# Ordering the expert-weight split in the SBUF weight ring against the split pieces' stores to DRAM

A Trainium2 kernel in raw Bass, reviewed for correctness before it was run.

## The reference

~~~python
import numpy as np
import jax
import jax.numpy as jnp
def _softmax(x, axis=-1):
    return jax.nn.softmax(x, axis=axis)
def _gelu(x):
    return jax.nn.gelu(x, approximate=True)
def _silu(x):
    return jax.nn.silu(x)
def _sigmoid(x):
    return jax.nn.sigmoid(x)
def _layernorm(x, axis=-1, eps=1e-05):
    m = jnp.mean(x, axis=axis, keepdims=True)
    v = jnp.var(x, axis=axis, keepdims=True)
    return (x - m) / jnp.sqrt(v + eps)
def _scatter_add(tgt, idx, src, axis=0):
    return tgt.at[idx].add(src)
def _segment_sum(src, seg, n):
    return jax.ops.segment_sum(src, seg, n)
kernel_name = 'mk_prb_d1_jaxref_r4_bec89c'
def setup_inputs(seed: int=0):
    np.random.seed(seed)
    _w = jnp.asarray
    def _L0_attn_setup():
        import math
        import jax, jax.numpy as jnp
        import numpy as np
        HID = 256
        H = 8
        D = HID // H
        CHUNK = 12
        PAST = 13 - 1
        FUT = 0
        CTX = CHUNK + PAST + FUT
        SOFTCAP = 50.0
        Q_SCALE = D ** (-0.5) / math.log(2)
        K_SCALE = math.log(1.0 + math.e) / math.log(2)
        def _extract_block_context(x, num_blocks):
            xp = jnp.pad(x, ((0, 0), (PAST, FUT + CHUNK - 1), (0, 0), (0, 0)))
            idx = jnp.arange(num_blocks)[:, None] * CHUNK + jnp.arange(CTX)[None, :]
            return xp[:, idx]
        def _rel_shift(x):
            B, Hh, nb, bs, pos_len = x.shape
            x = jnp.pad(x, ((0, 0), (0, 0), (0, 0), (0, 0), (0, CTX + 1 - pos_len)))
            x = x.reshape(B, Hh, nb, bs * (CTX + 1))[..., :bs * CTX]
            return x.reshape(B, Hh, nb, bs, CTX)
        key = jax.random.key(seed)
        ks = jax.random.split(key, 8)
        B, S = (4, 1536)
        P = CTX + 1
        std = HID ** (-0.5)
        return {'hidden_states': jax.random.normal(ks[0], (B, S, HID), jnp.float32), 'position_embeddings': jax.random.normal(ks[1], (P, HID), jnp.float32), 'Wq': jax.random.normal(ks[2], (HID, HID), jnp.float32) * std, 'Wk': jax.random.normal(ks[3], (HID, HID), jnp.float32) * std, 'Wv': jax.random.normal(ks[4], (HID, HID), jnp.float32) * std, 'Wpost': jax.random.normal(ks[5], (HID, HID), jnp.float32) * std, 'Wrel': jax.random.normal(ks[6], (HID, HID), jnp.float32) * std, 'per_dim_scale': jnp.zeros((D,), jnp.float32)}
    _L0_attn_in = _L0_attn_setup()
    def _L0_ffn_setup():
        import jax, jax.numpy as jnp
        import numpy as np
        DIM = 256
        HID = 704
        E = 8
        TOP_K = 2
        EPS = 1e-06
        def _rmsnorm(x, w):
            var = jnp.mean(jnp.square(x), axis=-1, keepdims=True)
            return x * jax.lax.rsqrt(var + EPS) * w
        key = jax.random.key(seed)
        ks = jax.random.split(key, 5)
        x = jax.random.normal(ks[0], (4, 512, DIM), dtype=jnp.float32)
        norm_weight = jnp.ones((DIM,), dtype=jnp.float32)
        router_weight = jax.random.normal(ks[1], (E, DIM), dtype=jnp.float32) * 0.02
        gate_up_weight = jax.random.normal(ks[2], (E, 2 * HID, DIM), dtype=jnp.float32) * (0.02 / np.sqrt(E))
        down_weight = jax.random.normal(ks[3], (E, DIM, HID), dtype=jnp.float32) * (0.02 / np.sqrt(E))
        residual_alpha = jnp.float32(1.0)
        return {'x': x, 'norm_weight': norm_weight, 'router_weight': router_weight, 'gate_up_weight': gate_up_weight, 'down_weight': down_weight, 'residual_alpha': residual_alpha}
    _L0_ffn_in = _L0_ffn_setup()
    _d = {'L0_attn_hidden_states': _L0_attn_in['hidden_states'], 'L0_attn_position_embeddings': _L0_attn_in['position_embeddings'], 'L0_attn_Wq': _L0_attn_in['Wq'], 'L0_attn_Wk': _L0_attn_in['Wk'], 'L0_attn_Wv': _L0_attn_in['Wv'], 'L0_attn_Wpost': _L0_attn_in['Wpost'], 'L0_attn_Wrel': _L0_attn_in['Wrel'], 'L0_attn_per_dim_scale': _L0_attn_in['per_dim_scale'], 'L0_ffn_norm_weight': _L0_ffn_in['norm_weight'], 'L0_ffn_router_weight': _L0_ffn_in['router_weight'], 'L0_ffn_gate_up_weight': _L0_ffn_in['gate_up_weight'], 'L0_ffn_down_weight': _L0_ffn_in['down_weight'], 'L0_ffn_residual_alpha': _L0_ffn_in['residual_alpha']}
    _x0 = _d['L0_attn_hidden_states']
    _d['L0_attn_hidden_states'] = jax.random.normal(jax.random.fold_in(jax.random.key(seed), 1), (1, 4096, 256), dtype=_x0.dtype)
    del _x0
    return _d
def reference(L0_attn_hidden_states, L0_attn_position_embeddings, L0_attn_Wq, L0_attn_Wk, L0_attn_Wv, L0_attn_Wpost, L0_attn_Wrel, L0_attn_per_dim_scale, L0_ffn_norm_weight, L0_ffn_router_weight, L0_ffn_gate_up_weight, L0_ffn_down_weight, L0_ffn_residual_alpha):
    def _L0_attn_ref(hidden_states, position_embeddings, Wq, Wk, Wv, Wpost, Wrel, per_dim_scale):
        import math
        import jax, jax.numpy as jnp
        import numpy as np
        HID = 256
        H = 8
        D = HID // H
        CHUNK = 12
        PAST = 13 - 1
        FUT = 0
        CTX = CHUNK + PAST + FUT
        SOFTCAP = 50.0
        Q_SCALE = D ** (-0.5) / math.log(2)
        K_SCALE = math.log(1.0 + math.e) / math.log(2)
        def _extract_block_context(x, num_blocks):
            xp = jnp.pad(x, ((0, 0), (PAST, FUT + CHUNK - 1), (0, 0), (0, 0)))
            idx = jnp.arange(num_blocks)[:, None] * CHUNK + jnp.arange(CTX)[None, :]
            return xp[:, idx]
        def _rel_shift(x):
            B, Hh, nb, bs, pos_len = x.shape
            x = jnp.pad(x, ((0, 0), (0, 0), (0, 0), (0, 0), (0, CTX + 1 - pos_len)))
            x = x.reshape(B, Hh, nb, bs * (CTX + 1))[..., :bs * CTX]
            return x.reshape(B, Hh, nb, bs, CTX)
        B, S, _ = hidden_states.shape
        nb = (S + CHUNK - 1) // CHUNK
        pad = nb * CHUNK - S
        q = (hidden_states @ Wq.T).reshape(B, S, H, D)
        k = (hidden_states @ Wk.T).reshape(B, S, H, D)
        v = (hidden_states @ Wv.T).reshape(B, S, H, D)
        q = q * (Q_SCALE * jax.nn.softplus(per_dim_scale))
        k = k * K_SCALE
        q_blocked = jnp.pad(q, ((0, 0), (0, pad), (0, 0), (0, 0))).reshape(B, nb, CHUNK, H, D)
        k_ctx = _extract_block_context(k, nb)
        v_ctx = _extract_block_context(v, nb)
        matrix_ac = jnp.einsum('bnchd,bnkhd->bhnck', q_blocked, k_ctx)
        rel_k = (position_embeddings @ Wrel.T).reshape(-1, H, D)
        matrix_bd = jnp.einsum('bnchd,phd->bhncp', q_blocked, rel_k)
        matrix_bd = _rel_shift(matrix_bd)
        logits = matrix_ac + matrix_bd
        logits = jnp.tanh(logits / SOFTCAP) * SOFTCAP
        attn = jax.nn.softmax(logits, axis=-1)
        out = jnp.einsum('bhnck,bnkhd->bnchd', attn, v_ctx)
        out = out.reshape(B, nb * CHUNK, H * D)[:, :S]
        return out @ Wpost.T
    def _L0_ffn_ref(x, norm_weight, router_weight, gate_up_weight, down_weight, residual_alpha):
        import jax, jax.numpy as jnp
        import numpy as np
        DIM = 256
        HID = 704
        E = 8
        TOP_K = 2
        EPS = 1e-06
        def _rmsnorm(x, w):
            var = jnp.mean(jnp.square(x), axis=-1, keepdims=True)
            return x * jax.lax.rsqrt(var + EPS) * w
        normed = _rmsnorm(x, norm_weight)
        logits = jnp.einsum('bsd,ed->bse', normed, router_weight)
        probs = jax.nn.softmax(logits, axis=-1)
        topk_w, topk_idx = jax.lax.top_k(probs, TOP_K)
        topk_w = topk_w / jnp.sum(topk_w, axis=-1, keepdims=True)
        combine = jnp.sum(jax.nn.one_hot(topk_idx, E, dtype=normed.dtype) * topk_w[..., None], axis=-2)
        moe_out = jnp.zeros_like(x)
        for e in range(E):
            gu = jnp.einsum('bsd,hd->bsh', normed, gate_up_weight[e])
            gate, up = (gu[..., :HID], gu[..., HID:])
            hidden = jax.nn.silu(gate) * up
            out_e = jnp.einsum('bsh,dh->bsd', hidden, down_weight[e])
            moe_out = moe_out + combine[..., e, None] * out_e
        alpha = jnp.clip(residual_alpha, -0.5, 2.0)
        return x + alpha * moe_out
    x = L0_attn_hidden_states
    xn = _layernorm(x, axis=-1)
    x = x + _L0_attn_ref(xn, L0_attn_position_embeddings, L0_attn_Wq, L0_attn_Wk, L0_attn_Wv, L0_attn_Wpost, L0_attn_Wrel, L0_attn_per_dim_scale) + _L0_ffn_ref(xn, L0_ffn_norm_weight, L0_ffn_router_weight, L0_ffn_gate_up_weight, L0_ffn_down_weight, L0_ffn_residual_alpha)
    return x
_drawn_inputs = setup_inputs
def setup_inputs(seed=0):
    import zlib
    import numpy as np
    out = dict(_drawn_inputs(seed))
    spreads = {'L0_attn_per_dim_scale': (0.0, 0.363), 'L0_ffn_norm_weight': (1.0, 0.6)}
    factors = {'L0_ffn_router_weight': 8.0, 'L0_ffn_gate_up_weight': 8.0, 'L0_ffn_down_weight': 8.0}
    for name, (base, spread) in spreads.items():
        noise = np.random.default_rng([zlib.crc32(name.encode()), seed]).standard_normal(out[name].shape)
        drawn = base * np.exp(spread * noise) if base else spread * noise
        out[name] = jnp.asarray(drawn.astype(out[name].dtype))
    for name, factor in factors.items():
        out[name] = (out[name] * factor).astype(out[name].dtype)
    return out
~~~

## The kernel before

This version failed with a data race:

~~~text
RaceCondition: Single-core race (core 0)
WRITE(w_ring_64) without proper synchronization with prior op READ(w_ring_64) that updates s_wst0 to 16, but this WRITE only waited on s_wst0 >= 0. The prior op is SDMA packets on SWDGE queue 0 (qPoolDynamic) engines 0,1,2,3,4,5,6,7,8,9,10,11,12,13,14,15 (#0 on engine 0).
Prior Instruction I-847 :  PL DMACopy wait:S[s_spl]>=1 out=[dt.float32@w_split_set+7798784:[[4352, 256], [1, 1], [1, 1088]]] in=[dt.float32@w_ring_64_set+8704:[[26112, 128], [4352, 2], [1, 1088]]] queue=qPoolDynamic mode=Copy oob_is_err=True cce_op=AluOpType.bypass single_packet=False ant_dge_precooked=False  update:S[s_wst0]+=16
Current Instruction I-2072 : ACT Activation wait:S[s_raw0]>=32 out=[dt.float32r@w_ring_64_set+8704:[[26112, 128], [1, 1088]]] in=[dt.float32@raw_65_set:[[4352, 128], [1, 1088]], 0, 1, 0] func=ActivationFunctionType.Copy  update:S[s_hi]++1
~~~

Parts that the change does not touch are left out, as marked.

~~~python
from contextlib import ExitStack
import numpy as np
import concourse.bass as bass
from concourse import mybir
ALU = mybir.AluOpType
ACT = mybir.ActivationFunctionType
F32 = mybir.dt.float32
F32R = mybir.dt.float32r
I32 = mybir.dt.int32
AX_X = mybir.AxisListType.X
P = 128
T, D = 4096, 256
KD = D // P
H, DH = 8, 32
HM = 5
HC = P // DH
CHUNK, PAST = 12, 12
CTX = CHUNK + PAST
NPOS = CTX + 1
SOFTCAP = 50.0
Q_SCALE = DH ** -0.5 / np.log(2.0)
K_SCALE = np.log(1.0 + np.e) / np.log(2.0)
LN_EPS, RMS_EPS = 1e-5, 1e-6
GB = 9
GQ = GB * CHUNK
GK = GQ + PAST
NWIN = 3
NG = -(-(-(-T // CHUNK)) // GB)
LASTT = T - (NG - 1) * GQ
NODD, NEVEN = GB // 2, GB - GB // 2
HK = GK // 2
ORDER = list(range(-1, GB, 2)) + list(range(0, GB, 2))
HV = DH + 1
E, HID = 8, 704
TT = T // P
NB = (2 * T + E * (P - 1)) // P
NB_MIN = 2 * T // P
HALF = HID // 2
HCH = -(-HID // P)
HIDP = HCH * P
GU_COLS = KD * 2 * HID
WC = GU_COLS + HCH * D
NRING = 3
HI, LO = 0, 1
PASSES = ((HI, HI), (HI, LO), (LO, HI))
REST = HID - (HCH - 1) * P
NPC = 4
PC = WC // NPC
NST = 4
NXG = 5
DX = D + 4
NXW = 7
LPE = 2 * NPC
PCS = 2 * NPC
TB = 8
NSTEP = 5
OOB = 2 * T
ALPHA_LO, ALPHA_HI = -0.5, 2.0
C_TRI, C_ONE, C_IOTA = 0, P, 2 * P
C_MASK = 3 * P
C_TOK = C_MASK + GQ
C_OOB = C_TOK + TT
C_BLK = C_OOB + 1
C_EXP = C_BLK + NB
C_REP = C_EXP + E
NC = C_REP + GK
C_ID = NC
C_IN = C_ID + P
C_OUT = C_IN + GK
def constants():
    c = np.zeros((P, C_OUT + GK), np.float32)
    p = np.arange(P)
    c[:, C_ID:C_ID + P] = np.eye(P)
    c[:, C_TRI:C_TRI + P] = p[:, None] < p[None, :]
    c[:, C_ONE:C_ONE + P] = 1.0
    c[:, C_IOTA:C_IOTA + P] = p[None, :]
    blk = np.repeat(ORDER, CHUNK)
    before = blk[PAST:][None, :] - blk[:, None]
    c[:GK, C_MASK:C_MASK + GQ] = (before >= 0) & (before <= 1)
    c[:, C_TOK:C_TOK + TT] = P * np.arange(TT)[None, :] + p[:, None] + 1
    c[:, C_OOB] = OOB + 1 + p
    c[:, C_BLK:C_BLK + NB] = P * np.arange(NB)[None, :]
    c[:, C_EXP:C_EXP + E] = np.arange(E)[None, :]
    row = (blk + 1) * CHUNK + np.tile(np.arange(CHUNK), GB + 1)
    c[row, C_IN + np.arange(GK)] = 1.0
    c[np.arange(GK), C_OUT + np.roll(row, -PAST)] = 1.0
    key = np.arange(GK)
    c[:, C_REP:C_REP + GK] = (p % DH)[:, None] == (key // HK * CHUNK + key % CHUNK)[None, :]
    return c
def program(nc, x, pos_t, wq, wk, wv, wpost, wrel, dim_scale, norm_w, router_t, w_raw, alpha, const_d,
            xn_d, bd_d, w_split, out):
    with ExitStack() as ctx:
        cursor = [-(-nc.sbuf_base // 32) * 32]
        def sb(name, shape, dt=F32, at=None):
            n = 4 * int(np.prod(shape[1:]))
            if at is None:
                at = cursor[0]
                cursor[0] += -(-n // 32) * 32
            return nc.alloc_sbuf_tensor_at(name, shape, dt, offset=at)
        def sem(name):
            return ctx.enter_context(nc.semaphore(name))
        psum = ctx.enter_context(nc.psum_tensor("psum", [P, 8, 512], F32))
        const = sb("const", [P, NC])
        att_w = sb("att_w", [P, 2, KD, D])
        WQ, WK = range(2)
        vp_w = sb("vp_w", [P, 2, 2, KD, D], F32R)
        WV, WP = range(2)
# ... lines 108 to 139 left out
        def tile8(i):
            return spare[:, i, :].rearrange("p (t e) -> p t e", e=E)
        sizes = dict(win=(NWIN + 1) * D, xnT=2 * KD * GK, qT=4 * KD * GQ, kT=4 * KD * GK, bd=2 * H * NPOS,
                     shb=2 * H * CTX, rep=2 * H * DH, relT=2 * KD * GQ, v1=5 * H * HV, ex=2 * H * GQ, xw=NXW * D, o=D, res=2 * D)
# ... lines 144 to 211 left out
        s_spl = sem("s_spl")
        s_wst = [sem(f"s_wst{i}") for i in range(PCS)]
        s_w = sem("s_w")
        s_st = sem("s_st")
        s_rt = sem("s_rt")
        s_sq = sem("s_sq")
        s_xn = sem("s_xn")
        s_xnd = sem("s_xnd")
        s_ra = sem("s_ra")
        s_xnst = [sem(f"s_xnst{i}") for i in range(5)]
        s_sst = sem("s_sst")
        s_nt = sem("s_nt")
        s_nte = sem("s_nte")
        s_lg = sem("s_lg")
        s_ea = sem("s_ea")
        s_cnt = sem("s_cnt")
        s_oh = sem("s_oh")
        s_inv = sem("s_inv")
        s_tab = sem("s_tab")
        s_rel = sem("s_rel")
        s_qs = sem("s_qs")
        s_ini = sem("s_ini")
        s_win = [sem(f"s_win{i}") for i in range(NWIN + 1)]
        s_xr = [sem(f"s_xr{i}") for i in range(NXW)]
        s_xs = sem("s_xs")
        s_nb = sem("s_nb")
        s_rb = sem("s_rb")
        s_rtw = sem("s_rtw")
        s_stok = sem("s_stok")
        s_t = sem("s_t")
        s_te = sem("s_te")
        s_q = sem("s_q")
        s_k = sem("s_k")
        s_v = sem("s_v")
        s_qe = sem("s_qe")
        s_ke = sem("s_ke")
        s_ve = sem("s_ve")
        s_bd = sem("s_bd")
        s_bde = sem("s_bde")
        s_bdw = [sem(f"s_bdw{i}") for i in range(2)]
        s_band = [sem(f"s_band{i}") for i in range(2)]
        s_s = sem("s_s")
        s_th = sem("s_th")
        s_ex = sem("s_ex")
        s_mk = sem("s_mk")
        s_mkd = sem("s_mkd")
        s_pv = sem("s_pv")
        s_rc = sem("s_rc")
        s_rep = sem("s_rep")
        s_rt2 = sem("s_rt2")
        s_rte = sem("s_rte")
        s_o = sem("s_o")
        s_ot = sem("s_ot")
        s_ote = sem("s_ote")
        s_po = sem("s_po")
        s_r2 = sem("s_r2")
        s_out = [sem(f"s_out{i}") for i in range(2)]
        s_g = [sem(f"s_g{i}") for i in range(NXG)]
        s_xt = sem("s_xt")
        s_xte = sem("s_xte")
        s_xtl = sem("s_xtl")
        s_gt = sem("s_gt")
        s_up = sem("s_up")
        s_sg = sem("s_sg")
        s_h = sem("s_h")
        s_ht = sem("s_ht")
        s_hta = sem("s_hta")
        s_htb = sem("s_htb")
        s_htl = sem("s_htl")
        s_dn = sem("s_dn")
        s_y = sem("s_y")
        s_sc = sem("s_sc")
        TPS = 4
        S_R = TT // TPS + 1
        S_HOT = S_R + 5
        S_OH = S_R + 11
        NBAT = 2 * TT // TB
        XCH = TT // 4
        X0 = XCH // 2
        PARTS = [(0, X0), (X0, XCH)] + [(i * XCH, (i + 1) * XCH) for i in range(1, TT // XCH)]
        def window(g):
            return g % NWIN if g < NG - 1 else NWIN
        def tokens(g):
            return min((g + 1) * GQ, T) - g * GQ
        def stores(g, b):
            return sum(i % 2 == b for i in range(g + 1))
        def piece(n):
            return E - 1 - n // NPC, slice(n % NPC * PC, (n % NPC + 1) * PC)
        def split_slot(e):
            return e if e < NRING else 1 if e >= E - 2 else e % 2
        def split_stores(n):
            return sum(piece(m)[0] >= NRING for m in range(n % PCS, n, PCS))
        NSPL = E * NPC
        CHUNKS = [(0, X0), (X0, XCH), (XCH, 2 * XCH), (2 * XCH, TT)]
        XND = XCH
        def normalised(eng, t):
            if t < XND:
                eng.wait_ge(s_xn, t + 1)
            else:
                eng.wait_ge(s_xnd, t - XND + 1)
        def logit_tiles(s):
            return range(TPS * (s - 1), TPS * s) if 1 <= s and TPS * s <= TT else range(0)
        def late_tiles(s):
            return range(XCH, 2 * XCH) if s == 1 else range(2 * XCH + 4 * (s - 3), 2 * XCH + 4 * (s - 2)) if 3 <= s <= 6 else ()
        def pieces(s):
            n = s - 3
            return range(n, n + 1) if 0 <= n < NSPL else range(0)
        def x_bank(b):
            return {0: 4, 1: 5}.get(b, 7)
        def tile_rows(dram, i):
            first, last = PARTS[i]
            return dram[first * P:last * P, 0:D].rearrange("(t p) d -> p t d", p=P)
        def near_rows(g):
            t0 = g * GQ - PAST if g else 0
            end, rows = g * GQ + GQ, []
            while t0 < end:
                n = min(end, (t0 // P + 1) * P) - t0
                rows.append((t0 // P, t0 % P, t0 - (g * GQ - PAST), n))
                t0 += n
            return rows
        def windows(g):
            return sum(len(near_rows(i)) if i < NWIN else 1 for i in range(g + 1) if window(i) == window(g))
        def stage(eng, blocks, b, work):
            if 0 <= b < NB_MIN:
                work(b)
            elif NB_MIN <= b < NB:
                with eng.If(blocks > b):
                    work(b)
        block = ctx.enter_context(nc.Block())
        @block.sync
        def _(sp):
            def load_part(i):
                first, last = PARTS[i]
                sp.dma_start(x_all[:, first:last, :], tile_rows(x, i)).then_inc(s_x[i], 16)
            load_part(0)
            for i in range(HC):
                sp.dma_start(q_scale[DH * i:DH * (i + 1), 1:2], dim_scale).then_inc(s_dim, 16)
            sp.dma_start(turns_raw[:, :], const_d[:, C_ID:C_OUT + GK]).then_inc(s_tr, 16)
            sp.dma_start(const[:, :], const_d[:, 0:NC]).then_inc(s_const, 16)
            load_part(1)
            for i, w in enumerate((wq, wk)):
                sp.dma_start(att_w[:, i, :, :], w.rearrange("(k p) e -> p k e", p=P)).then_inc(s_attw, 16)
            for i, w in enumerate((wv, wpost)):
                sp.dma_start(vp_raw[:, i, :, :], w.rearrange("(k p) e -> p k e", p=P)).then_inc(s_vpw, 16)
            load_part(2)
            sp.dma_start(pos_s[:, :, :], pos_t.rearrange("(k p) e -> p k e", p=P)).then_inc(s_rb, 16)
            sp.dma_start(wrel_s, wrel.rearrange("(k p) e -> p k e", p=P)).then_inc(s_rb, 16)
            sp.dma_start(rt_w[:, 0, :, :], router_t.rearrange("(k p) e -> p k e", p=P)).then_inc(s_small, 16)
            for k in range(KD):
                sp.dma_start(nwp[:, k:k + 1], norm_w[:, k * P:(k + 1) * P].rearrange("a p -> p a")).then_inc(s_small, 16)
            sp.dma_start(al[:, 0:1], alpha.to_broadcast([P, 1])).then_inc(s_small, 16)
            sp.wait_ge(s_ini, 6)
            for g in range(NWIN):
                for tile, first, row, n in near_rows(g):
                    sp.wait_ge(s_xn, tile + 1)
                    sp.dma_start(win[row:row + n, window(g), :], xn_all[first:first + n, tile, :]).then_inc(
                        s_win[window(g)], 16)
            for i in range(3, len(PARTS)):
                load_part(i)
            def rows_stored(done, g):
                for i, (first, last) in enumerate(PARTS):
                    if max(g * GQ - PAST, 0) < last * P and (g + 1) * GQ > first * P:
                        sp.wait_ge(done[i], 16)
            def load_window(g):
                b = window(g)
                if b < NWIN:
                    sp.wait_ge(s_t, g - NWIN + 1)
                    sp.wait_ge(s_xs, g - NWIN + 1)
                rows_stored(s_xnst, g)
                sp.dma_start(win[0:PAST + tokens(g), b, :],
                             xn_d[g * GQ - PAST:g * GQ + tokens(g), 0:D]).then_inc(s_win[b], 16)
            def load_x(g):
                if g >= NXW:
                    sp.wait_ge(s_r2, g - NXW + 1)
                sp.dma_start(xw[PAST:PAST + tokens(g), g % NXW, :], x[g * GQ:g * GQ + tokens(g), :]).then_inc(
                    s_xr[g % NXW], 16)
            def flat_out(g):
                sp.wait_ge(s_bde, g + 1)
                sp.dma_start(bd_d[g], bd[0:GQ, g % 2, :, :].rearrange("q n h -> q (n h)")).then_inc(s_bdw[g % 2], 16)
            def shift_in(g):
                b = g % 2
# ... lines 393 to 402 left out
            def load_expert(e, i):
                sp.wait_ge(s_w, 1 + 16 * ((e - NRING) * LPE + i))
                half, cols = i // NPC, slice(i % NPC * PC, (i % NPC + 1) * PC)
                sp.dma_start(w_ring[:, e % NRING, half, cols].bitcast(F32), w_split[e, :, half, cols]).then_inc(s_w, 16)
            load_x(0)
# ... lines 408 to 422 left out
            sp.wait_ge(s_tab, 7)
            for i in range(PCS):
                sp.wait_ge(s_wst[i], 16 * split_stores(NSPL + i))
            for e in range(NRING, E):
                done = sp.value_load(first_blk[0:1, e - 2:e - 1], min_val=1, max_val=NB)
# ... lines 428 to 434 left out
        def _(pool):
# ... lines 436 to 440 left out
            def split(n):
                e, cols = piece(n)
                hi, lo = w_ring[:, split_slot(e), HI, cols], w_ring[:, split_slot(e), LO, cols]
                pool.wait_ge(s_hi, n + 1)
                pool.tensor_tensor(lo, raw[:, n % NST, :], hi.bitcast(F32), ALU.subtract).then_inc(s_spl, 1)
                if e >= NRING:
                    pool.wait_ge(s_spl, n + 1)
                    pool.dma_start(w_split[e, :, :, cols], w_ring[:, split_slot(e), :, cols].bitcast(F32)).then_inc(
                        s_wst[n % PCS], 16)
            def gather(b):
                if b >= NXG:
                    pool.wait_ge(s_h, b - NXG + 1)
                pool.indirect_dma_start(
                    out=xg[:, b % NXG, :], out_offset=None, in_=xn_d,
                    in_offset=bass.IndirectOffsetOnAxis(ap=gat_i[:, b:b + 1], axis=0),
                    bounds_check=T - 1, oob_is_err=False).then_inc(s_g[b % NXG], 16)
            pool.memset(win[:, 0, :], 0.0).then_inc(s_ini, 1)
            pool.memset(win[:, NWIN, :], 0.0).then_inc(s_ini, 1)
            pool.memset(v1[:, :, :, DH:HV], 1.0).then_inc(s_ini, 1)
            pool.memset(o_sb[:, :, :], 0.0).then_inc(s_ini, 1)
            pool.memset(spread[:, :, :, :], 0.0).then_inc(s_ini, 1)
            pool.memset(xw[:, :, :], 0.0).then_inc(s_ini, 1)
            pool.wait_ge(s_vph, 1)
            pool.tensor_tensor(vp_w[:, LO, :, :, :], vp_raw[:, :, :, :], vp_w[:, HI, :, :, :].bitcast(F32),
                               ALU.subtract).then_inc(s_vpl, 1)
            for s in range(NG + 3):
                if s == NG - 1:
                    pool.wait_ge(s_tab, 7)
                    for i in range(len(PARTS)):
                        pool.wait_ge(s_xnst[i], 16)
                    pool.wait_ge(s_sst, 16)
                    pool.wait_ge(s_rel, 1)
                if s >= NG - 1:
                    gather(s - (NG - 1))
                if s < NG:
                    add_x(s)
                if 0 <= s - 3 < NG:
                    g = s - 3
                    pool.wait_ge(s_ex, g + 1)
                    pool.tensor_tensor(ex[0:GK, g % 2, 0:HM, :], ex[0:GK, g % 2, 0:HM, :],
                                       mask.rearrange("p (a n) -> p a n", a=1).to_broadcast([GK, HM, GQ]),
                                       ALU.mult).then_inc(s_mk, 1)
                for n in pieces(s):
                    split(n)
            def scatter(b):
                pool.wait_ge(s_y, b + 1)
                pool.wait_ge(s_sc, 16 * b)
                pool.indirect_dma_start(
                    out=out, out_offset=bass.IndirectOffsetOnAxis(ap=sca_i[:, b:b + 1], axis=0),
                    in_=y[:, b % 2, :], in_offset=None, bounds_check=T - 1, oob_is_err=False,
                    compute_op=ALU.add).then_inc(s_sc, 16)
            for b in range(4, NXG):
                gather(b)
            blocks = pool.value_load(in_use[0:1, 0:1], min_val=NB_MIN, max_val=NB)
            for i in range(2):
                pool.wait_ge(s_out[i], 16 * stores(NG - 1, i))
            for b in range(NB):
                stage(pool, blocks, b + NXG, gather)
                stage(pool, blocks, b, scatter)
            total = pool.value_load(in_use[0:1, 1:2], min_val=16 * NB_MIN, max_val=16 * NB)
            pool.wait_ge(s_sc, total)
        @block.scalar
        def _(act):
            act.wait_ge(s_qs, 1)
            act.activation(q_scale[:, 3:4], q_scale[:, 2:3], ACT.Exp, scale=-1.0).then_inc(s_ea, 1)
            act.wait_ge(s_qs, 2)
            act.activation(q_scale[:, 5:6], q_scale[:, 4:5], ACT.Ln).then_inc(s_ea, 1)
            def deviation(i):
                first, last = CHUNKS[i]
                act.wait_ge(s_st, i + 1)
                act.activation(small[:, 0, first:last], small[:, 1, first:last], ACT.Sqrt).then_inc(s_sq, 1)
            def normalise(first, last):
                for t in range(first, last):
                    act.activation(xn_all[:, t, :], x_all[:, t, :], ACT.Identity, bias=small[:, 6, t:t + 1],
                                   scale=small[:, 2, t:t + 1]).then_inc(s_xn, 1)
            def store_xn(i):
                first, last = PARTS[i]
                normalised(act, min(last, XND) - 1)
                normalised(act, last - 1)
                act.dma_start(tile_rows(xn_d, i), xn_all[:, first:last, :]).then_inc(s_xnst[i], 16)
            def store_scale():
                act.wait_ge(s_stok, 1)
                act.dma_start(xn_d[:, D:D + 1].rearrange("(t p) a -> p (t a)", p=P), s_tok[:, :],
                              allow_slow_non_contiguous=True).then_inc(s_sst, 16)
            def load_raw(n):
                if n < NSPL:
                    e, cols = piece(n)
                    if n == 0:
                        act.wait_ge(s_vpl, 1)
                        act.wait_ge(s_turns, 1)
                    if n >= NST:
                        act.wait_ge(s_spl, n - NST + 1)
                    act.dma_start(raw[:, n % NST, :], w_raw[e, :, cols]).then_inc(s_raw[n % NST], 16)
            def normed_evac(t):
                act.wait_ge(s_nt, t + 1)
                if t >= 2:
                    act.wait_ge(s_lg, t - 1)
                act.activation(nrmT[:, t % 2, :, :], psum[:, 4, D:2 * D].rearrange("p (k n) -> p k n", k=KD),
                               ACT.Copy).then_inc(s_nte, 1)
            def round_piece(n):
                e, cols = piece(n)
                if split_slot(e) == 0 and split_slot(piece(n - 1)[0]) != 0:
                    for i in range(len(PARTS)):
                        act.wait_ge(s_xnst[i], 16)
                    act.wait_ge(s_nt, TT)
                if e == 2:
                    act.wait_ge(s_xnd, TT - XND)
                if n >= PCS:
                    act.wait_ge(s_wst[n % PCS], 16 * split_stores(n))
                act.wait_ge(s_raw[n % NST], 16 * (n // NST + 1))
                act.activation(w_ring[:, split_slot(e), HI, cols], raw[:, n % NST, :], ACT.Copy).then_inc(s_hi, 1)
            for i in range(2):
                deviation(i)
                act.wait_ge(s_nb, i + 1)
                normalise(*CHUNKS[i])
                store_xn(i)
            act.wait_ge(s_vpw, 32)
            act.activation(vp_w[:, HI, :, :, :], vp_raw[:, :, :, :], ACT.Copy).then_inc(s_vph, 1)
            def round_x(b):
                act.wait_ge(s_xt, b + 1)
                if b >= 2:
                    act.wait_ge(s_up, b - 1)
                loaded = act.value_load(blk_load[0:1, b:b + 1], min_val=1, max_val=1 + 16 * LPE * (E - NRING))
                act.wait_ge(s_w, loaded)
                for k in range(KD):
                    ins = act.activation(xT[:, b % 2, HI, k, :], psum[:, x_bank(b), k * P:(k + 1) * P], ACT.Copy,
                                         scale=nwp[:, k:k + 1])
                ins.then_inc(s_xte, 1)
            def evac_x(g):
                act.wait_ge(s_t, g + 1)
                if g:
                    act.wait_ge(s_v, g)
                turned = psum[:, 2, 0:KD * GK].rearrange("p (k n) -> p k n", k=KD)
                act.activation(xv[:, HI, :, :], turned, ACT.Copy)
                act.activation(xnT[:, g % 2, :, :], turned, ACT.Copy).then_inc(s_te, 1)
            def repeat(g):
                act.wait_ge(s_band[g % 2], 48 * (g // 2 + 1))
                if g == 0:
                    act.wait_ge(s_ini, 6)
                if g >= 2:
                    act.wait_ge(s_rt2, g - 1)
                act.activation(spread[0:GQ, g % 2, :, 0:CTX],
                               shifted[0:GQ, g % 2, :, :, :].rearrange("p a n h -> p h (a n)"), ACT.Copy).then_inc(s_rep, 1)
            act.wait_ge(s_qs, 3)
            evac_x(0)
            for s in range(NG + NSTEP):
                lt = logit_tiles(s)
                for n in pieces(s):
                    round_piece(n)
                if s == 1:
                    deviation(2)
                if s == 3:
                    deviation(3)
                    act.wait_ge(s_st, len(CHUNKS) + 1)
                    act.activation(small[:, 3, :], small[:, 4, :], ACT.Sqrt).then_inc(s_sq, 1)
                if s == S_R + 1:
                    act.wait_ge(s_ra, 1)
                    act.activation(tile8(2), tile8(1), ACT.Exp).then_inc(s_ea, 1)
                if 0 <= s - 3 < NG:
                    g = s - 3
                    act.wait_ge(s_s, g + 1)
                    sc = psum[0:GK, 0:HC, 0:KD * GQ]
                    act.activation(sc, sc, ACT.Tanh, scale=1.0 / SOFTCAP).then_inc(s_th, 1)
                    act.wait_ge(s_th, g + 1)
                    if g >= 2:
                        act.wait_ge(s_pv, g - 1)
                    act.activation(ex[0:GK, g % 2, :, :].rearrange("p (i h) n -> p i (h n)", i=HC), sc, ACT.Exp,
                                   scale=SOFTCAP).then_inc(s_ex, 1)
                for n in pieces(s - 1):
                    load_raw(n + NST)
                if lt:
                    normed_evac(lt[0])
                if 0 <= s - 2 < NG:
                    repeat(s - 2)
                if s < NG:
                    act.wait_ge(s_v, s + 1)
                    if s == 0:
                        act.wait_ge(s_ini, 6)
                    if s >= 5:
                        act.wait_ge(s_pv, s - 4)
                    act.activation(v1[0:GK, s % 5, :, 0:DH], psum[0:GK, 5, 0:D].rearrange("p (h n) -> p h n", h=H),
                                   ACT.Copy).then_inc(s_ve, 1)
                if s + 1 < NG:
                    evac_x(s + 1)
                if lt:
                    normed_evac(lt[1])
                if s < NG:
                    act.wait_ge(s_q, s + 1)
                    if s >= 4:
                        act.wait_ge(s_s, s - 3)
                    act.activation(qT[:, s % 4, :, :], psum[:, 0, 0:KD * GQ].rearrange("p (k n) -> p k n", k=KD),
                                   ACT.Copy, scale=q_scale[:, 0:1]).then_inc(s_qe, 1)
                if lt:
                    normed_evac(lt[2])
                    normed_evac(lt[3])
                if s == 0:
                    for n in range(NST):
                        load_raw(n)
                for i in range(2, len(PARTS)):
# ... lines 640 to 664 left out
        def _(dve):
# ... lines 666 to 670 left out
            def row(i, shape):
                return small[:, i, :].rearrange("p (t a) -> p t a", a=1).to_broadcast(shape)
            S8 = [P, TT, E]
            link(dve.memset(rel_bd[:, :, :, :], 0.0))
            dve.wait_ge(s_tr, 16)
            dve.tensor_copy(turns[:, :], turns_raw[:, :]).then_inc(s_turns, 1)
            dve.wait_ge(s_dim, 16 * HC)
            link(dve.tensor_scalar(q_scale[:, 6:7], q_scale[:, 1:2], -1.0, None, ALU.mult))
            dve.tensor_tensor(q_scale[:, 2:3], q_scale[:, 1:2], q_scale[:, 6:7], ALU.max).then_inc(s_qs, 1)
            dve.wait_ge(s_ea, 1)
            dve.tensor_scalar(q_scale[:, 4:5], q_scale[:, 3:4], 1.0, None, ALU.add).then_inc(s_qs, 1)
            dve.wait_ge(s_ea, 2)
            dve.wait_ge(s_qs, 2)
            link(dve.tensor_scalar(q_scale[:, 6:7], q_scale[:, 4:5], -1.0, None, ALU.add))
            link(dve.tensor_scalar(q_scale[:, 7:8], q_scale[:, 6:7], 0.0, None, ALU.is_equal))
            link(dve.tensor_tensor(q_scale[:, 6:7], q_scale[:, 6:7], q_scale[:, 7:8], ALU.add))
            link(dve.reciprocal(q_scale[:, 6:7], q_scale[:, 6:7]))
# ... lines 688 to 690 left out
            link(dve.scalar_tensor_tensor(out=q_scale[:, 6:7], in0=q_scale[:, 1:2], scalar=0.0,
                                          in1=q_scale[:, 6:7], op0=ALU.max, op1=ALU.add))
            dve.tensor_scalar(q_scale[:, 0:1], q_scale[:, 6:7], float(Q_SCALE), None, ALU.mult).then_inc(s_qs, 1)
            mean, var = mv[:, :, 0], mv[:, :, 1]
            def tile_stats(first, last):
# ... lines 696 to 704 left out
            def spread_of(i):
                c = slice(*CHUNKS[i])
                dve.tensor_scalar(small[:, 1, c], var[:, c], LN_EPS, None, ALU.add).then_inc(s_st, 1)
                dve.wait_ge(s_sq, i + 1)
                link(dve.reciprocal(small[:, 2, c], small[:, 0, c]))
                dve.scalar_tensor_tensor(out=small[:, 6, c], in0=mean[:, c], scalar=-1.0, in1=small[:, 2, c],
                                         op0=ALU.mult, op1=ALU.mult).then_inc(s_nb, 1)
            def token_scale():
                link(dve.tensor_tensor(small[:, 5, :], small[:, 2, :], small[:, 2, :], ALU.mult))
                link(dve.tensor_tensor(small[:, 5, :], small[:, 5, :], var, ALU.mult))
                dve.tensor_scalar(small[:, 4, :], small[:, 5, :], RMS_EPS, None, ALU.add).then_inc(s_st, 1)
                dve.wait_ge(s_sq, len(CHUNKS) + 1)
                dve.reciprocal(s_tok[:, :], small[:, 3, :]).then_inc(s_stok, 1)
# ... lines 718 to 732 left out
            def routing():
# ... lines 734 to 751 left out
                def hot_of(hot):
                    link(dve.tensor_reduce(small[:, 7, :], tile8(9), AX_X, ALU.min))
                    link(dve.tensor_scalar(small[:, 7, :], small[:, 7, :], float(E), None, ALU.add))
                    link(dve.tensor_tensor(hot, eidx, row(7, S8), ALU.is_equal))
                best(tile8(3), 0)
# ... lines 757 to 769 left out
                link(dve.reciprocal(small[:, 2, :], small[:, 2, :]))
                link(dve.tensor_scalar(small[:, 2, :], small[:, 2, :], al[:, 1:2], None, ALU.mult))
                link(dve.tensor_tensor(small[:, 0, :], small[:, 0, :], small[:, 2, :], ALU.mult))
                link(dve.tensor_tensor(small[:, 1, :], small[:, 1, :], small[:, 2, :], ALU.mult))
# ... lines 774 to 787 left out
                yield
                dve.tensor_scalar(in_use[:, 0:1], e8i[0:1, 1, E - 1:E], 7, None, ALU.logical_shift_right).then_inc(s_tab, 1)
                dve.tensor_scalar(in_use[:, 1:2], e8i[0:1, 1, E - 1:E], 3, None, ALU.logical_shift_right).then_inc(s_tab, 1)
                link(dve.tensor_copy(e8i[:, 2, :], e8[:, 2, :]))
                dve.tensor_scalar(first_blk[:, :], e8i[0:1, 2, :], 7, None, ALU.logical_shift_right).then_inc(s_tab, 1)
                link(dve.tensor_tensor(tile8(14), tile8(14), tile8(13), ALU.subtract))
                link(dve.tensor_tensor(tile8(14), tile8(14),
# ... lines 795 to 797 left out
                for k in range(2):
# ... lines 799 to 801 left out
                    link(dve.tensor_copy(sl_i[:, 0, :], small[:, 3, :]))
                    link(dve.tensor_scalar(sl_i[:, 1, :], sl_i[:, 0, :], P - 1, None, ALU.bitwise_and))
                    link(dve.tensor_scalar(sl_i[:, 2, :], sl_i[:, 0, :], 7, 7, ALU.logical_shift_right,
                                           ALU.logical_shift_left))
# ... lines 806 to 813 left out
                link(dve.tensor_reduce(bef[:, 0, :], be[:, :, :], AX_X, ALU.add))
                link(dve.tensor_scalar(bef[:, 0, :], bef[:, 0, :], float(E - 1), None, ALU.min))
                link(dve.tensor_scalar(bef[:, 3, :], bef[:, 0, :], 1.0 - NRING, 0.0, ALU.add, ALU.max))
                dve.tensor_scalar(blk_load[:, :], bef[:, 3, :], 16.0 * LPE, 1.0, ALU.mult, ALU.add).then_inc(s_tab, 1)
# ... lines 818 to 823 left out
                def per(a, n):
                    return a.rearrange("p (t a) -> p t a", a=1).to_broadcast([P, TB, n])
                for j in range(NBAT):
                    yield
# ... lines 828 to 844 left out
                link(dve.tensor_tensor(tab[:, 2, :], tab[:, 2, :], tab[:, 0, :], ALU.add))
                dve.tensor_scalar(sca_i[:, :], tab[:, 2, :], -1.0, None, ALU.add).then_inc(s_tab, 1)
                yield
            def hidden(b):
# ... lines 849 to 872 left out
            for s in range(NG + NSTEP):
# ... lines 874 to 922 left out
                if s < NG:
# ... lines 924 to 926 left out
                    dve.tensor_scalar(kT[:, s % 4, :, :], psum[:, 1, 0:KD * GK].rearrange("p (k n) -> p k n", k=KD),
                                      float(K_SCALE), None, ALU.mult).then_inc(s_ke, 1)
                    dve.wait_ge(s_bd, s + 1)
                    if s >= 2:
# ... lines 931 to 952 left out
            def weigh(b):
                dve.wait_ge(s_dn, b + 1)
                if b >= 2:
                    dve.wait_ge(s_sc, 16 * (b - 1))
                dve.tensor_scalar(y[:, b % 2, :], psum[:, 6, 0:D], slot_w[:, b:b + 1], None, ALU.mult).then_inc(s_y, 1)
            blocks = dve.value_load(in_use[0:1, 0:1], min_val=NB_MIN, max_val=NB)
            for b in range(1, NB + 2):
# ... lines 960 to 964 left out
        def _(pe):
            def mm(out_ap, lhs, rhs, first, last):
                return pe.matmul(out_ap, lhs, rhs, start=first, stop=last)
            def moved(out_ap):
                return out_ap.bitcast(F32R)
            def logits(t):
                if t >= 1:
# ... lines 972 to 1005 left out
            def turn_x(b):
# ... lines 1007 to 1017 left out
                ins.then_inc(s_xt, 1)
            slots = [None] * NB
            def gate_up(b):
                slots[b] = pe.value_load(blk_slot[0:1, b:b + 1], min_val=0, max_val=NRING - 1)
                pe.wait_ge(s_xtl, b + 1)
                for j in (0, 1, 2, 3) if b else (2, 3, 0, 1):
                    if b and j == 0:
                        pe.wait_ge(s_sg, b)
                    if b and j == 2:
                        pe.wait_ge(s_h, b)
                    if not b and j == 2:
                        pe.wait_ge(s_ex, NG)
                    for k in range(KD):
# ... lines 1031 to 1035 left out
                    if b and j == 1:
                        ins.then_inc(s_gt, 1)
                    if not b and j == 3:
                        ins.then_inc(s_up, 1)
                ins.then_inc(s_up if b else s_gt, 1)
            def turn_h(b):
                pe.wait_ge(s_h, b + 1)
# ... lines 1043 to 1049 left out
            def down(b):
                pe.wait_ge(s_hta, b + 1)
                pe.wait_ge(s_htb, b + 1)
                if b:
                    pe.wait_ge(s_y, b)
                slot = slots[b] if b < NB_MIN else pe.value_load(blk_slot[0:1, b:b + 1], min_val=0, max_val=NRING - 1)
                for c in range(HCH):
                    for ph, pw in PASSES if c < HCH - 1 else PASSES[:2]:
                        first = GU_COLS + c * D
                        w = w_ring[:, bass.ds(slot, 1), pw, first:first + D].rearrange("p s n -> p (s n)")
# ... lines 1060 to 1220 left out
def weights(gate_up, down):
# ... lines 1222 to 1224 left out
    w[:, :, GU_COLS:] = dn.reshape(E, D, HCH, P).transpose(0, 3, 2, 1).reshape(E, P, HCH * D)
    return w
def kernel(**inputs):
    import concourse.bacc as _bacc
    from concourse.bass_utils import run_bass_kernel_spmd as _run
    def arr(name):
        return np.asarray(inputs[name])
    def turned(a, *axes):
        return np.ascontiguousarray(np.transpose(a, axes))
    arrays = {
        "x": np.ascontiguousarray(arr("L0_attn_hidden_states").reshape(T, D)),
# ... lines 1236 to 1249 left out
    args = [nc.dram_tensor("in_" + n, a.shape, mybir.dt.from_np(a.dtype), kind="ExternalInput").ap() for n, a in arrays.items()]
    args.append(nc.dram_tensor("xn_d", (T, DX), F32, kind="Internal").ap())
    args.append(nc.dram_tensor("bd_d", (NG, GQ, NPOS * H), F32, kind="Internal").ap())
    args.append(nc.dram_tensor("w_split", (E, P, 2, WC), F32, kind="Internal").ap())
    args.append(nc.dram_tensor("out", (T, D), F32, kind="ExternalOutput").ap())
    program(nc, *args)
    r = _run(nc, [{"in_" + n: a for n, a in arrays.items()}], core_ids=[0])
    return r.results[0]["out"].reshape(1, T, D)
~~~

## The change

Expert weights arrive in 32 pieces. ScalarE rounds each to float32r, the Pool engine forms the remainder, and both halves sit in a three-slot ring that also stages the experts which must go to `w_split` in DRAM. The change finds, for each piece, the last earlier piece that used the same ring slot and columns. The rounding write then waits for that piece's store to finish, instead of always for the store eight pieces back.

~~~diff
--- before.py
+++ after.py
@@ -298,8 +298,11 @@
         def piece(n):
             return E - 1 - n // NPC, slice(n % NPC * PC, (n % NPC + 1) * PC)
         def split_slot(e):
             return e if e < NRING else 1 if e >= E - 2 else e % 2
+        def piece_under(n):
+            same = [m for m in range(n % NPC, n, NPC) if split_slot(piece(m)[0]) == split_slot(piece(n)[0])]
+            return same[-1] if same else None
         def split_stores(n):
             return sum(piece(m)[0] >= NRING for m in range(n % PCS, n, PCS))
         NSPL = E * NPC
         CHUNKS = [(0, X0), (X0, XCH), (XCH, 2 * XCH), (2 * XCH, TT)]
@@ -544,10 +547,11 @@
                         act.wait_ge(s_xnst[i], 16)
                     act.wait_ge(s_nt, TT)
                 if e == 2:
                     act.wait_ge(s_xnd, TT - XND)
-                if n >= PCS:
-                    act.wait_ge(s_wst[n % PCS], 16 * split_stores(n))
+                under = piece_under(n)
+                if under is not None:
+                    act.wait_ge(s_wst[under % PCS], 16 * split_stores(under + PCS))
                 act.wait_ge(s_raw[n % NST], 16 * (n // NST + 1))
                 act.activation(w_ring[:, split_slot(e), HI, cols], raw[:, n % NST, :], ACT.Copy).then_inc(s_hi, 1)
             for i in range(2):
                 deviation(i)
~~~

## The check

The check is the build for the chip, then a run in the instruction-level simulator with its race detector on. The run must end, and the outputs must be finite and agree with the reference within bounds. The ways it can end:

A. it passes
B. a data race: two accesses to the same memory (SBUF, PSUM or DRAM) that nothing orders, a PSUM bank conflict among them
C. a semaphore race: a wait that different increments can meet, or an increment or clear that is not ordered with a wait and can change what the wait sees
D. deadlock or hang: instructions wait on each other for ever, whether the build finds the cycle, the simulator stops, or the run times out
E. NaN or inf turns up in an output or on the way
F. wrong values: finite, but they differ from the reference by more than the check allows
G. a read of memory that was never written or still holds another tile's data, or an access out of bounds
H. the build refuses the kernel: no space, an operand or instruction that the hardware rules do not allow, or a check of the builder such as low-precision accumulation
I. the chip stops the program with an error

## The review, before the run

**Slot map.** `piece(n)` gives e = 7 − n//4. `split_slot` gives e=7→1, 6→1, 5→1, 4→0, 3→1, 2→2, 1→1, 0→0. The old eight-back wait fitted strict alternation between two slots. Here experts 7, 6 and 5 all use slot 1, so piece 4 overwrote piece 0 with no wait. That is the reported race.

**Waits, worked by number** (first column of each expert; the other three are alike):
- n=4: under=0, `s_wst[0]` ≥ 16·split_stores(8) = 16.
- n=8: under=4, `s_wst[4]` ≥ 16·split_stores(12) = 16.
- n=12: first use of slot 0, under=None.
- n=16: under=8, `s_wst[0]` ≥ 16·split_stores(16) = 32.
- n=20: first use of slot 2, under=None.
- n=24: under=16, `s_wst[0]` ≥ 16·split_stores(24) = 48.
- n=28: under=12, `s_wst[4]` ≥ 16·split_stores(20) = 32.

`split_stores(under + PCS)` ranges up to and including `under`, so each target counts the store that matters. `under is not None` treats piece 0 correctly. Every `under` belongs to an expert ≥ NRING, so it has a store.

**LO half.** Pool writes LO only after `pool.wait_ge(s_hi, n + 1)`, and ScalarE raises `s_hi` only after its store wait. The LO write therefore inherits the order. Pool's read of the older HI is ordered too, because the store is issued after `pool.wait_ge(s_spl, n + 1)`.

**Shared store semaphores.** Residues 0–3 carry three stores (pieces 0, 8, 16) and residues 4–7 carry two (4, 12). The Trainium skill's DMA page warns that two DMAs in flight on one semaphore can meet a wait early. Piece 8's store follows round 8, which follows the wait at n=4 for piece 0. Piece 12's store follows the wait at n=8 for piece 4. Piece 16's follows its own round's wait for piece 8. No two are in flight together. Sync's final targets, 48 and 32, match the totals.

**Dropped waits.** The old waits at n=12 and n=20 are gone. Piece 4's store is now covered at n=8. Pieces 12–15 are covered at n=28–31, before slot 0 is overwritten, and Sync still waits on every `s_wst` before it loads experts.

**Deadlock.** Piece n is rounded at step n+3. Round 4, at step 7, waits for a store issued right after split 0 in Pool's step 3. ScalarE already waited for that split at step 4, through `load_raw`'s `act.wait_ge(s_spl, n - NST + 1)`. Later distances are at least four pieces. The store itself depends on nothing later.

**Slots 0 and 2 on first use.** Slot 0 begins at step 15, behind all `s_xnst` and `act.wait_ge(s_nt, TT)`. Logit tiles end at step 8, so that wait can be met. Window DMAs out of `xn_all` should be ordered through `s_win`, then PE's `s_t`, which ScalarE waits on. Slot 2 begins at step 23 behind `s_xnd` ≥ 24. Slot 1 was fully written by pieces 0–3 before the old report, with no complaint.

**Raw staging.** `raw` is reloaded only after `s_spl` shows Pool's use done, and `s_raw` targets are 16·(n//4+1). Safe.

**Final contents.** Slots 0, 1 and 2 are last written by experts 0, 1 and 2, as the ring's readers expect. Arithmetic, shapes, dtypes and SBUF space do not change.

**Least trust.** The first writes into slots 0 and 2 deserve it least. The earlier run stopped at piece 4, so those writes were never exercised in this arrangement. The allocation lines that say what else shares that memory are left out. A reader guarded by neither `s_xnst`/`s_nt` nor `s_xnd` would show as another race. Nothing visible points to one.

Chances: A 75%, B 12%, C 3%, D 4%, E 1%, F 3%, G 1%, H 1%, I 0%.

Forecast: A.

## The result

The version produced NaN or inf.

~~~text
NonfiniteError: xn_d has 384 nan elements, 1.153846153846154% of the runs that the gather moves
~~~

## The repair

A later version passed the same check. Against the failing version:

~~~diff
--- before.py
+++ after.py
@@ -42,19 +42,19 @@
 WC = GU_COLS + HCH * D
 NRING = 3
 HI, LO = 0, 1
 PASSES = ((HI, HI), (HI, LO), (LO, HI))
 REST = HID - (HCH - 1) * P
 NPC = 4
 PC = WC // NPC
 NST = 4
 NXG = 5
-DX = D + 4
+DX = D + 1
 NXW = 7
 LPE = 2 * NPC
 PCS = 2 * NPC
 TB = 8
 NSTEP = 5
 OOB = 2 * T
 ALPHA_LO, ALPHA_HI = -0.5, 2.0
 C_TRI, C_ONE, C_IOTA = 0, P, 2 * P
 C_MASK = 3 * P
~~~

## Why

The changed lines are not the cause. The fault was already in the kernel: rows of `xn_d` are wider than what is written into them, and the gather moves whole rows.

**Width.** `DX = D + 4` with D = 256 makes 260 columns. The tensor is `nc.dram_tensor("xn_d", (T, DX), F32, kind="Internal")`, so the host fills none of it.

**Writers.** Two kinds of store to `xn_d` appear.
- `store_xn` goes through `tile_rows`, which selects `dram[first * P:last * P, 0:D]`, columns 0 to 255.
- `store_scale` writes `xn_d[:, D:D + 1]`, column 256.

Columns 257, 258 and 259 have no visible writer, and the simulator fills unwritten memory with NaN.

**Reader.** `gather(b)` passes `in_=xn_d` and writes `xg[:, b % NXG, :]`. Nothing narrows the row, so the three unwritten columns travel with it. `load_window` reads only `0:D` and is not exposed.

**The message.** A gather takes one row for each of 128 partitions. That is 128 × 260 = 33,280 elements, of which 128 × 3 = 384 are never written. 384 / 33,280 = 3/260 = 1.153846 %, the tool's figure exactly. A missing tile or a missing scale column would give other numbers.

**Not an ordering fault.** Before the first gather Pool waits for `s_tab`, every `s_xnst[i]`, `s_sst` and `s_rel`. The stores to columns 0 to 256 have therefore landed. No wait can help for columns that nothing stores.

**Why it appears now.** There are ceil(4096/12) = 342 chunks in groups of 9, so NG = 38. Pool issues `gather(0)` in step 37. `pieces(s)` places the 32 splits in steps 3 to 34, ahead of it in Pool's code. The earlier version stopped at the race on `w_ring_64`. With that race gone the run got as far as a gather. The message does not say which gather. Any that moves 128 rows gives the same count, and `gather(0)` is the first in Pool's order.

**The repair.** Its only line is `DX = D + 1`. A row is then columns 0 to 256, and `store_xn` and `store_scale` cover all of them. The gather no longer has an unwritten column to move. This removes the read of unwritten memory; it does not hide it by a memset or a looser check.

The new waits on `piece_under(n)` have nothing to do with the NaN. They are unchanged in the version that passed, so that run also supports them as the cure for the earlier race.

**Not settled.** Whether any computation used the padding is not fully shown, since `turn_x` and the allocation of `xg` are left out. Why four extra columns were allocated is not shown. Gathering only the first 257 columns of 260-wide rows, or zeroing the padding, might be other repairs; neither was run.

## On a chip

Probably only the checker objects: on a chip the gather would copy whatever bytes DRAM held in three columns, and the version without those columns passes, which suggests the outputs do not depend on them. This rests on the code and the later run. Harm would follow only if a line not printed above computed with those columns.

## The review in hindsight

The review's work on the ring was right: the slot map, the five wait targets and the no-deadlock argument are all consistent with the later version, which passed with those lines unchanged. It missed the fault by stopping there.

A sound step was applied too narrowly: "The earlier run stopped at piece 4, so those writes were never exercised". The review applied this only to "The first writes into slots 0 and 2". The same reasoning covers everything later in the kernel, including every gather and scatter. "Arithmetic, shapes, dtypes and SBUF space do not change" is true of the change, but it does not show that the unchanged shapes are sound, and no run shown before the review had got past the race.

The printed lines were enough. `DX = D + 4` against stores of `0:D` and `D:D + 1` leaves three columns without a writer, and `in_=xn_d` in `gather` reads the full row. The tensor is `kind="Internal"`, so the host fills none of it. Listing writers and readers of each internal DRAM tensor by column would have shown it. The review follows `w_split` carefully but never examines the contents of `xn_d`, and it gave E 1%.

## What to carry to other kernels

When a change clears a failure that stopped the run early, treat all code after the old stopping point as untested, not only the lines near the change. For each internal DRAM tensor, compare the columns its stores write with the columns its loads move. Padding in a row width that no store fills becomes a read of unwritten memory once an indirect gather moves whole rows, even if nothing computes with it. A NaN count that factors into rows times a small number of columns suggests columns that nothing had filled: check for padding, and for a narrow store that the reader does not wait for.
